# A change to a kernel

A Trainium2 kernel in Tile for eight cores. Each change is traced through the code before it is run; then its result is given, and at the end why.

## The inputs

From the reference program:

~~~python
kernel_name = 'mk_adj_ffn_d1_adj_r2_54eb05'
~~~

The reference program's inputs, by name, type and shape, before any split over the cores:

~~~text
x: bfloat16 [1354, 256]
adj: bfloat16 [1354, 1354]
L0_gnn_Wq: bfloat16 [256, 2048]
L0_gnn_Wk: bfloat16 [256, 2048]
L0_gnn_Wv: bfloat16 [256, 2048]
L0_gnn_Wout: bfloat16 [2048, 256]
L0_ffn_Wg: bfloat16 [256, 8]
L0_ffn_bg: bfloat16 [8]
L0_ffn_W1: bfloat16 [8, 256, 1024]
L0_ffn_b1: bfloat16 [8, 1024]
L0_ffn_W2: bfloat16 [8, 1024, 256]
L0_ffn_b2: bfloat16 [8, 256]
~~~

## The kernel

This version passes the check below.

~~~python
import concourse.bass as bass
from concourse import mybir
BF = mybir.dt.bfloat16
F32 = mybir.dt.float32
ALU = mybir.AluOpType
ACTF = mybir.ActivationFunctionType
AX = mybir.AxisListType
ET = mybir.EngineType
N = 1354
D = 256
T = 170
MT = 11
NQ = 8 * T
KW = 1366
TS = (96, 74)
T0 = (0, 96)
EPS = 1e-5
def input_shard_spec():
    return {"L0_gnn_Wout": (("core_a", "core_b", "hbm"), None)}
def kernel(tc, ins, outs):
    nc = tc.nc
    groups = [list(range(8))]
    x, adj = ins["x"], ins["adj"]
    out = outs[0]
    pid = nc.partition_id()
    s0 = pid * 169 + pid // 4
    off = 6 - (pid % 4) * 2
    with (
        tc.sbuf_pool(name="const", bufs=1) as cst,
        tc.sbuf_pool(name="regA", bufs=1) as ra,
        tc.sbuf_pool(name="regB", bufs=1) as rb,
        tc.sbuf_pool(name="wff", bufs=1) as wf,
        tc.sbuf_pool(name="sm", bufs=1) as sm,
        tc.psum_pool(name="ps", bufs=1) as psp,
        tc.manual_schedule(engines={ET.PE, ET.Activation, ET.DVE, ET.SP, ET.Pool}),
    ):
        count = [0]
        def ptile(shape, dt, bank):
            count[0] += 1
            return psp.tile(shape, dt, name=f"ps{count[0]}", offset=2048 * bank)
        idb = cst.tile([128, 128], BF, name="idb")
        idf = cst.tile([128, 128], F32, name="idf")
        for t in (idb, idf):
            nc.gpsimd.memset(t[:], 0.0)
            nc.gpsimd.affine_select(out=t[:], in_=t[:], pattern=[[-1, 128]], compare_op=ALU.not_equal,
                                    fill=1.0, base=0, channel_multiplier=1)
        iot = cst.tile([128, 8], F32, name="iot")
        nc.gpsimd.iota(iot[:], pattern=[[1, 8]], base=0, channel_multiplier=0, allow_small_or_imprecise_dtypes=True)
        nhalf = cst.tile([128, 2], F32, name="nhalf")
        nc.vector.memset(nhalf[:], -0.5)
        onesf = cst.tile([1, 128], F32, name="onesf")
        nc.vector.memset(onesf[:], 1.0)
        scr = cst.tile([1, 8], F32, name="scr")
        nc.vector.memset(scr[:], 0.0)
        z16 = cst.tile([128, 176], BF, name="z16")
        nc.vector.memset(z16[:], 0.0)
        z10 = cst.tile([80, TS[1]], BF, name="z10")
        nc.vector.memset(z10[:], 0.0)
        wqkv = [ra.tile([128, 2, 2048], BF, name="w" + "qkv"[i], offset=8192 * i) for i in range(3)]
        nms = ["L0_gnn_Wq", "L0_gnn_Wk", "L0_gnn_Wv"]
        def load_w(eng, i, k):
            eng.dma_start(out=wqkv[i][:, k, :], in_=ins[nms[i]][128 * k : 128 * k + 128, :])
        wj = cst.tile([128, 512], BF, name="wj")
        nc.vector.memset(wj[:], 0.0)
        load_w(nc.scalar, 0, 0)
        nc.scalar.activation(out=scr[:, 0:1], in_=scr[:, 1:2], func=ACTF.Exp)
        xt = [sm.tile([TS[i], D], BF, name=f"x{i}") for i in range(2)]
        for i in range(2):
            nc.sync.dma_start(out=xt[i][:], in_=x[bass.ds(s0 + T0[i], TS[i]), :])
        adjS = rb.tile([86, 2, 1408], BF, name="adjS", offset=3 * 5504)
        AR = (86, 84)
        for h in range(2):
            nc.sync.dma_start(out=adjS[0 : AR[h], h, 0:N], in_=adj[bass.ds(s0 + 86 * h, AR[h]), :])
        load_w(nc.sync, 0, 1)
        for i in (1, 2):
            for k in range(2):
                load_w(nc.sync, i, k)
        wo = cst.tile([128, 2, D], BF, name="wo")
        nc.sync.dma_start(out=wo[:], in_=ins["L0_gnn_Wout"].rearrange("(k p) d -> p k d", p=128))
        wg = cst.tile([128, 2, 8], BF, name="wg")
        nc.sync.dma_start(out=wg[:], in_=ins["L0_ffn_Wg"].rearrange("(k p) e -> p k e", p=128))
        b1n = cst.tile([64, 128], BF, name="b1n")
        nc.sync.dma_start(out=b1n[:], in_=ins["L0_ffn_b1"].rearrange("e (f p) -> (e f) p", p=128))
        b2s = cst.tile([8, D], BF, name="b2s")
        nc.sync.dma_start(out=b2s[:], in_=ins["L0_ffn_b2"][:, :])
        bgs = cst.tile([1, 8], BF, name="bgs")
        nc.sync.dma_start(out=bgs[:], in_=ins["L0_ffn_bg"].rearrange("(o e) -> o e", o=1))
        qkv = [[rb.tile([128, KW], BF, name="qkv"[i] + f"T{dh}", offset=5504 * i + 2752 * dh) for dh in range(2)] for i in range(3)]
        qT, kT, vT = qkv
        vo = cst.tile([128, MT, D + 1], BF, name="vo")
        nc.gpsimd.memset(adjS[:, :, N:1408], 0.0)
        for dh in range(2):
            nc.gpsimd.memset(kT[dh][:, 1348:KW], 0.0)
        nc.gpsimd.memset(vo[:, :, D : D + 1], 1.0)
        nc.gpsimd.memset(vo[64:128, 10, 0:D], 0.0)
        ve1 = sm.tile([128, 2], F32, name="ve1")
        nc.vector.memset(ve1[:], 1.0)
        rs1 = sm.tile([128, 2], F32, name="rs1")
        mv1 = []
        for i, p in enumerate(TS):
            st = sm.tile([p, 6], F32, name=f"st{i}")
            nc.vector.bn_stats(out=st[:], in_=xt[i][:])
            mv = sm.tile([p, 2], F32, name=f"mv{i}")
            nc.vector.bn_aggr(out=mv[:], in_=st[:])
            nc.vector.tensor_scalar(out=ve1[:p, i : i + 1], in0=mv[:, 1:2], scalar1=EPS, scalar2=None, op0=ALU.add)
            mv1.append(mv)
        nc.gpsimd.tensor_tensor(out=rs1[:], in0=ve1[:], in1=nhalf[:], op=ALU.pow)
        with nc.allow_low_precision("0/1 selection"):
            nc.vector.tensor_reduce(out=z16[:, 80:96], in_=idb[:].rearrange("k (r a) -> k a r", a=16), axis=AX.X, op=ALU.add)
            nc.vector.tensor_reduce(out=z10[:, 64:74], in_=idb[0:80, 0:80].rearrange("k (r a) -> k a r", a=10), axis=AX.X, op=ALU.add)
        xn1 = []
        for i, p in enumerate(TS):
            xn = sm.tile([p, D], BF, name=f"xn{i}")
            nc.vector.tensor_scalar(out=xn[:], in0=xt[i][:], scalar1=mv1[i][:, 0:1], scalar2=rs1[:p, i : i + 1], op0=ALU.subtract, op1=ALU.mult)
            xn1.append(xn)
        amx = sm.tile([86, 2], F32, name="amx")
        junk = sm.tile([86, N], BF, name="junk")
        for h in range(2):
            nc.scalar.activation(out=junk[0 : AR[h], :], in_=adjS[0 : AR[h], h, 0:N], func=ACTF.Abs, accum_out=amx[0 : AR[h], h : h + 1])
        gown = sm.tile([128, MT, T], BF, name="gown")
        gall = sm.tile([128, 8, MT * T], BF, name="gall")
        xnT = cst.tile([128, 2, T], BF, name="xnT")
        def xn_transpose(i):
            p = TS[i]
            pt = ptile([128, 2, 96], BF, 6 + i)
            for k in range(2):
                nc.tensor.transpose(out=pt[:, k, :p], in_=xn1[i][:, 128 * k : 128 * k + 128], identity=idb[:p, :p])
            nc.vector.tensor_copy(xnT[:, :, T0[i] : T0[i] + p], pt[:, :, :p])
        def adj_transpose(lo, hi, bank):
            pt = ptile([128, 6, T], BF, bank)
            for m in range(lo, hi):
                for h in range(2):
                    nc.tensor.transpose(out=pt[:, m - lo, 86 * h : 86 * h + AR[h]], in_=adjS[0 : AR[h], h, 128 * m : 128 * m + 128],
                                        identity=idb[: AR[h], : AR[h]])
            ge = sm.tile([128, 6, T], BF, name=f"ge{lo}")
            nc.scalar.activation(out=ge[:, : hi - lo, :], in_=pt[:, : hi - lo, :], func=ACTF.Exp, scale=2.0)
            nc.vector.scalar_tensor_tensor(out=gown[:, lo:hi, :], in0=pt[:, : hi - lo, :], scalar=0.0, in1=ge[:, : hi - lo, :],
                                           op0=ALU.not_equal, op1=ALU.mult)
        wps = ptile([128, 512], F32, 5)
        for _ in range(9):
            nc.tensor.matmul(wps[:], lhsT=wj[:, 0:128], rhs=wj[:], start=True, stop=True)
        xn_transpose(0)
        xn_transpose(1)
        for h in range(2):
            nc.vector.tensor_scalar(out=adjS[0 : AR[h], h, N : N + 1], in0=amx[0 : AR[h], h : h + 1], scalar1=0.0, scalar2=None, op0=ALU.is_equal)
        adj_transpose(0, 6, 4)
        adj_transpose(6, 11, 3)
        osb = sm.tile([128, 10, D], BF, name="osb")
        osl = sm.tile([80, D], BF, name="osl")
        rcv = [sm.tile([128, 4, D], BF, name="rcv0"), sm.tile([128, 2, D], BF, name="rcv3"), sm.tile([128, 4, D], BF, name="rcv1"), sm.tile([80, D], BF, name="rcv2")]
        fin = [sm.tile([TS[i], D], BF, name=f"fin{i}") for i in range(2)]
        fall = [sm.tile([TS[i], 8, D], BF, name=f"fall{i}") for i in range(2)]
        with tc.collective(replica_groups=groups, shared_outs=[gall[:]] + [t[:] for t in rcv + fall], sems=7) as cc:
            inc = cc.remote_dma_broadcast_einops(gall[:], gown[:].rearrange("p m t -> p (m t)"), remote_sem=cc.sems[0], repeat="R p f -> S p R f")
            gtrig = cc.last_trigger
            cc.wait_inc(cc.sems[0], inc, acquire=[gall[:]])
            w1 = [wf.tile([128, 2, 1024], BF, name=f"w1_{e}") for e in range(8)]
            w2 = [wf.tile([128, 8, D], BF, name=f"w2_{e}") for e in range(8)]
            for e in range(8):
                ld = nc.sync.dma_start(out=w1[e][:], in_=ins["L0_ffn_W1"][e].rearrange("(k p) f -> p k f", p=128))
                if e == 0:
                    tc.add_manual_dep(ld.ins, gtrig.ins.name, mybir.DependencyInfo(mybir.DependencyClass.Sync, mybir.DependencyReason.DATA), reason="after the broadcast")
                nc.sync.dma_start(out=w2[e][:], in_=ins["L0_ffn_W2"][e].rearrange("(f p) d -> p f d", p=128))
            def project(ps, i, dh, c0, c1):
                for c in range(c0, c1):
                    for k in range(2):
                        o = 512 * (c // 3 - c0 // 3) + (c % 3) * T
                        nc.tensor.matmul(ps[:, o : o + T], lhsT=wqkv[i][:, k, 256 * c + 128 * dh : 256 * c + 128 * dh + 128],
                                         rhs=xnT[:, k, :], start=(k == 0), stop=(k == 1))
            def shifted(i, dh):
                return qkv[i][dh][:, bass.ds(off, 1360)].rearrange("p (n c) -> p c n", c=8)
            for i in range(2):
                for dh in range(2):
                    ps = ptile([128, 1536], F32, 3 * dh)
                    project(ps, i, dh, 0, 8)
                    cp = nc.vector.tensor_copy if dh else nc.scalar.copy
                    dst = shifted(i, dh)
                    cp(dst[:, 0:6, :].rearrange("p (b c) n -> p b c n", b=2),
                       ps[:, 0:1024].rearrange("p (b x) -> p b x", b=2)[:, :, 0:510].rearrange("p b (c n) -> p b c n", c=3))
                    cp(dst[:, 6:8, :], ps[:, 1024:1364].rearrange("p (c n) -> p c n", c=2))
            def v_unit(u):
                dh, b = u // 3, u % 3
                c0, c1 = 3 * b, min(3 * b + 3, 8)
                ps = ptile([128, 512], F32, 6 + u % 2)
                project(ps, 2, dh, c0, c1)
                nc.vector.tensor_copy(shifted(2, dh)[:, c0:c1, :], ps[:, 0 : (c1 - c0) * T].rearrange("p (c n) -> p c n", n=T))
            def vo_unit(u):
                ps = ptile([128, 2, D], F32, 6 + u % 2)
                ms = [m for m in (2 * u, 2 * u + 1) if m < MT]
                for i, m in enumerate(ms):
                    p = 128 if m < 10 else 74
                    for dh in range(2):
                        nc.tensor.matmul(ps[:p, i, :], lhsT=vT[dh][:, 6 + 128 * m : 6 + 128 * m + p], rhs=wo[:, dh, :],
                                         start=(dh == 0), stop=(dh == 1))
                p = 128 if u < 5 else 74
                nc.vector.tensor_copy(vo[:p, ms[0] : ms[-1] + 1, 0:D], ps[:p, 0 : len(ms), :])
            g4 = gall[:].rearrange("p r (m t) -> p r m t", t=T)
            PT = []
            def scores(m):
                p = 128 if m < 10 else 75
                ps = ptile([128, 1536], F32, 3 * (m % 2))
                for dh in range(2):
                    for n0 in (0, 512, 1024):
                        n1 = min(n0 + 512, N)
                        nc.tensor.matmul(ps[:p, n0:n1], lhsT=kT[dh][:, 6 + 128 * m : 6 + 128 * m + p], rhs=qT[dh][:, 6 + n0 : 6 + n1],
                                         start=(dh == 0), stop=(dh == 1))
                pt = ra.tile([128, NQ], BF, name=f"P{m}", offset=2752 * m)
                main = pt[:p, 0:1280].rearrange("p (j h r a) -> p h r j a", j=10, h=2, r=4)
                last = pt[:p, 1280:NQ].rearrange("p (h r a) -> p h r a", h=2, r=4)
                src = ps[:p, 0:N].rearrange("p (h x) -> p h x", h=2)[:, :, 0:676].rearrange("p h (r t) -> p h r t", t=169)
                srl = ps[:p, 160 : 160 + N].rearrange("p (h x) -> p h x", h=2)[:, :, 0:676].rearrange("p h (r t) -> p h r t", t=169)
                nc.scalar.activation(out=main, in_=src[:, :, :, 0:160].rearrange("p h r (j a) -> p h r j a", a=16), func=ACTF.Exp, scale=1.0 / 16)
                nc.scalar.activation(out=last, in_=srl[:, :, :, 0:10], func=ACTF.Exp, scale=1.0 / 16)
                PT.append(pt)
            def times_adj(m):
                p = 128 if m < 10 else 75
                pt = PT[m]
                mj = pt[:p, 0:1280].rearrange("p (j r a) -> p j r a", j=10, r=8)
                nc.vector.tensor_tensor(out=mj, in0=mj, in1=g4[:p, :, m, 0:160].rearrange("p r (j a) -> p j r a", a=16), op=ALU.mult)
                lj = pt[:p, 1280:NQ].rearrange("p (r a) -> p r a", r=8)
                nc.vector.tensor_tensor(out=lj, in0=lj, in1=g4[:p, :, m, 160:170], op=ALU.mult)
            v_unit(0)
            v_unit(1)
            for m in range(4):
                scores(m)
                v_unit(2 + m)
            scores(4)
            vo_unit(0)
            scores(5)
            vo_unit(1)
            scores(6)
            vo_unit(2)
            scores(7)
            vo_unit(3)
            times_adj(0)
            times_adj(1)
            scores(8)
            vo_unit(4)
            times_adj(2)
            times_adj(3)
            scores(9)
            vo_unit(5)
            times_adj(4)
            times_adj(5)
            scores(10)
            for m in range(6, MT):
                times_adj(m)
            wgf = cst.tile([128, 2, 8], F32, name="wgf")
            nc.vector.tensor_copy(wgf[:], wg[:])
            bgf = cst.tile([1, 8], F32, name="bgf")
            nc.vector.tensor_copy(bgf[:], bgs[:])
            b1T = cst.tile([128, 64], F32, name="b1T")
            b1p = ptile([128, 64], BF, 7)
            nc.tensor.transpose(out=b1p[:], in_=b1n[:], identity=idb[:64, :64])
            nc.vector.tensor_copy(b1T[:], b1p[:])
            nc.scalar.activation(out=scr[:, 2:3], in_=scr[:, 1:2], func=ACTF.Gelu)
            rc = cst.tile([128, MT], F32, name="rc")
            def attend(j):
                a = 16 if j < 10 else 10
                ps = ptile([128, D + 1], F32, j % 4)
                for m in range(MT):
                    p = 128 if m < 10 else 75
                    nc.tensor.matmul(ps[: 8 * a, :], lhsT=PT[m][:p, 128 * j : 128 * j + 8 * a], rhs=vo[:p, m, :],
                                     start=(m == 0), stop=(m == MT - 1))
                nc.vector.reciprocal(rc[: 8 * a, j : j + 1], ps[: 8 * a, D : D + 1])
                dst = osb[:, j, :] if j < 10 else osl[:]
                nc.scalar.mul(dst, ps[: 8 * a, 0:D], rc[: 8 * a, j : j + 1])
            def send(i, dst, src):
                inc = cc.remote_dma_broadcast_einops(dst, src, remote_sem=cc.sems[i], rearrange="R (S a) f -> S (R a) f")
                cc.wait_inc(cc.sems[i], inc, acquire=[dst])
            x2T = [cst.tile([128, 2, TS[i]], BF, name=f"x2T{i}") for i in range(2)]
            x2Tf = [cst.tile([128, 2, TS[i]], F32, name=f"x2Tf{i}") for i in range(2)]
            wbc = [cst.tile([128, 8, TS[i]], BF, name=f"wbc{i}") for i in range(2)]
            wT = [cst.tile([8, TS[i]], BF, name=f"wT{i}") for i in range(2)]
            base, xn2 = [None, None], [None, None]
            x1s, mvs, rss = [None, None], [None, None], [None, None]
            def head_sum(i):
                p = TS[i]
                ps = ptile([128, D], F32, 4)
                tiles = [(rcv[0], 4), (rcv[1], 2)] if i == 0 else [(rcv[2], 4)]
                j = 0
                for rt, nj in tiles:
                    for jj in range(nj):
                        nc.tensor.matmul(ps[:p, :], lhsT=z16[:, 80 - 16 * j : 80 - 16 * j + p], rhs=rt[:, jj, :], start=(j == 0), stop=(i == 0 and j == 5))
                        j += 1
                if i == 1:
                    nc.tensor.matmul(ps[:p, :], lhsT=z10[:, :], rhs=rcv[3][:], start=False, stop=True)
                x1 = sm.tile([p, D], F32, name=f"x1{i}")
                nc.vector.tensor_tensor(out=x1[:], in0=ps[:p, :], in1=xt[i][:], op=ALU.add)
                st = sm.tile([p, 6], F32, name=f"st2{i}")
                nc.vector.bn_stats(out=st[:], in_=x1[:])
                mv = sm.tile([p, 2], F32, name=f"mv2{i}")
                nc.vector.bn_aggr(out=mv[:], in_=st[:])
                ve = sm.tile([p, 1], F32, name=f"ve2{i}")
                nc.vector.tensor_scalar(out=ve[:], in0=mv[:, 1:2], scalar1=EPS, scalar2=None, op0=ALU.add)
                rs = sm.tile([p, 1], F32, name=f"rs2{i}")
                nc.gpsimd.tensor_tensor(out=rs[:], in0=ve[:], in1=nhalf[:p, 0:1], op=ALU.pow)
                x1s[i], mvs[i], rss[i] = x1, mv, rs
            def normalise(i):
                p = TS[i]
                xn = sm.tile([p, D], F32, name=f"xm{i}")
                nc.vector.tensor_scalar(out=xn[:], in0=x1s[i][:], scalar1=mvs[i][:, 0:1], scalar2=rss[i][:], op0=ALU.subtract, op1=ALU.mult)
                b = sm.tile([p, D], F32, name=f"base{i}")
                nc.gpsimd.tensor_tensor(out=b[:], in0=x1s[i][:], in1=xn[:], op=ALU.add)
                base[i], xn2[i] = b, xn
            def tok_transpose(i):
                p = TS[i]
                pt = ptile([128, 2, 96], F32, 5)
                for k in range(2):
                    nc.tensor.transpose(out=pt[:, k, :p], in_=xn2[i][:, 128 * k : 128 * k + 128], identity=idf[:p, :p])
                nc.scalar.copy(x2T[i][:], pt[:, :, :p])
                nc.vector.tensor_copy(x2Tf[i][:], pt[:, :, :p])
            gw = [None, None]
            tops = [None, None]
            def gate(i):
                p = TS[i]
                lg = ptile([128, 8], F32, 6)
                for k in range(2):
                    nc.tensor.matmul(lg[:p, :], lhsT=x2Tf[i][:, k, :], rhs=wgf[:, k, :], start=(k == 0), stop=False)
                nc.tensor.matmul(lg[:p, :], lhsT=onesf[:, :p], rhs=bgf[:], start=False, stop=True)
                l = sm.tile([p, 8], F32, name=f"l{i}")
                nc.vector.tensor_copy(l[:], lg[:p, :])
                m8 = sm.tile([p, 8], F32, name=f"m8{i}")
                nc.vector.max(out=m8[:], in_=l[:])
                df = sm.tile([p, 1], F32, name=f"df{i}")
                nc.vector.tensor_tensor(out=df[:], in0=m8[:, 0:1], in1=m8[:, 1:2], op=ALU.subtract)
                th = sm.tile([p, 1], F32, name=f"th{i}")
                nc.scalar.activation(out=th[:], in_=df[:], func=ACTF.Tanh, scale=0.5)
                ix = sm.tile([p, 8], mybir.dt.uint32, name=f"ix{i}")
                nc.vector.max_index(out=ix[:], in_max=m8[:], in_values=l[:])
                ixf = sm.tile([p, 2], F32, name=f"ixf{i}")
                nc.vector.tensor_copy(ixf[:], ix[:, 0:2])
                tops[i] = (th, ixf)
            def gate_weights(i):
                p = TS[i]
                th, ixf = tops[i]
                w12 = sm.tile([p, 2], F32, name=f"w12{i}")
                nc.vector.tensor_scalar(out=w12[:, 0:1], in0=th[:], scalar1=0.5, scalar2=0.5, op0=ALU.mult, op1=ALU.add)
                nc.vector.tensor_scalar(out=w12[:, 1:2], in0=th[:], scalar1=-0.5, scalar2=0.5, op0=ALU.mult, op1=ALU.add)
                wa = sm.tile([p, 8], F32, name=f"wa{i}")
                nc.vector.tensor_scalar(out=wa[:], in0=iot[:p, :], scalar1=ixf[:, 0:1], scalar2=w12[:, 0:1], op0=ALU.is_equal, op1=ALU.mult)
                wb = sm.tile([p, 8], F32, name=f"wb{i}")
                nc.vector.tensor_scalar(out=wb[:], in0=iot[:p, :], scalar1=ixf[:, 1:2], scalar2=w12[:, 1:2], op0=ALU.is_equal, op1=ALU.mult)
                w = sm.tile([p, 8], BF, name=f"gw{i}")
                nc.vector.tensor_tensor(out=w[:], in0=wa[:], in1=wb[:], op=ALU.add)
                gw[i] = w
            def gate_bcast(i):
                p = TS[i]
                for q in range(2):
                    pw = ptile([128, 4, 96], F32, 4 + q)
                    for e in range(4):
                        nc.tensor.matmul(pw[:, e, :p], lhsT=gw[i][:, 4 * q + e : 4 * q + e + 1].broadcast_to([p, 128]), rhs=idb[:p, :p], start=True, stop=True)
                    nc.scalar.copy(wbc[i][:, 4 * q : 4 * q + 4, :], pw[:, :, :p])
                pw = ptile([8, 96], BF, 6)
                nc.tensor.transpose(out=pw[:, :p], in_=gw[i][:], identity=idb[:p, :p])
                nc.scalar.copy(wT[i][:], pw[:, :p])
            acc = [None, None]
            hs, hws = {}, {}
            units = [(i, e) for i in range(2) for e in range(8)]
            both = ptile([128, 512], F32, 7)
            def up(u):
                i, e = units[u]
                p = TS[i]
                ps = ptile([128, 2, 512], F32, 2 * (u % 2))
                for f in range(8):
                    for k in range(2):
                        nc.tensor.matmul(ps[:, f // 4, (f % 4) * p : (f % 4) * p + p], lhsT=w1[e][:, k, 128 * f : 128 * f + 128],
                                         rhs=x2T[i][:, k, :], start=(k == 0), stop=(k == 1))
                h = rb.tile([128, 8, 96], BF, name=f"h{u % 2}", offset=1536 * (u % 2), tag=f"h{u % 2}")
                nc.vector.tensor_tensor(out=h[:, :, :p].rearrange("p (b f) t -> p b f t", b=2),
                                        in0=ps[:, :, 0 : 4 * p].rearrange("p b (f t) -> p b f t", f=4),
                                        in1=b1T[:, 8 * e : 8 * e + 8].rearrange("p (b f) -> p b f", b=2).unsqueeze(3).broadcast_to([128, 2, 4, p]), op=ALU.add)
                g = rb.tile([128, 8, 96], BF, name=f"g{u % 2}", offset=1536 * (2 + u % 2), tag=f"g{u % 2}")
                nc.scalar.activation(out=g[:, :, :p], in_=h[:, :, :p], func=ACTF.Gelu)
                hs[u] = g
            def weigh(u):
                i, e = units[u]
                p = TS[i]
                hw = rb.tile([128, 8, 96], BF, name=f"hw{u % 3}", offset=1536 * (4 + u % 3), tag=f"hw{u % 3}")
                nc.vector.tensor_tensor(out=hw[:, :, :p], in0=hs[u][:, :, :p], in1=wbc[i][:, e, :].unsqueeze(1).broadcast_to([128, 8, p]), op=ALU.mult)
                hws[u] = hw
            def down(u):
                i, e = units[u]
                p = TS[i]
                if e == 0:
                    acc[i] = both[:, 192 * i : 192 * i + 192].rearrange("p (k t) -> p k t", k=2)
                for f in range(8):
                    for dh in range(2):
                        nc.tensor.matmul(acc[i][:, dh, :p], lhsT=w2[e][:, f, 128 * dh : 128 * dh + 128], rhs=hws[u][:, f, :p],
                                         start=(e == 0 and f == 0 and dh == 0), stop=(e == 7 and f == 7), skip_group_check=True)
                if e == 0:
                    for dh in range(2):
                        nc.tensor.matmul(acc[i][:, dh, :p], lhsT=b2s[:, 128 * dh : 128 * dh + 128], rhs=wT[i][:], start=False, stop=False, skip_group_check=True)
            def finish(i):
                p = TS[i]
                mo = sm.tile([128, 2, 96], BF, name=f"mo{i}")
                nc.scalar.copy(mo[:, :, :p], acc[i][:, :, :p])
                pt = ptile([96, 2, 128], BF, 6)
                for k in range(2):
                    nc.tensor.transpose(out=pt[:p, k, :], in_=mo[:, k, :p], identity=idb[:, :])
                nc.vector.tensor_tensor(out=fin[i][:], in0=pt[:p].rearrange("p k d -> p (k d)"), in1=base[i][:], op=ALU.add)
                inc = cc.remote_dma_broadcast_einops(fall[i][:].rearrange("p r d -> p r d"), fin[i][:], remote_sem=cc.sems[4 + i], repeat="R p f -> S p R f")
                cc.wait_inc(cc.sems[4 + i], inc, acquire=[fall[i][:]])
                ov = out.rearrange("(h x) d -> h x d", h=2)
                rows = ov[:, 0:676, :].rearrange("h (r t) d -> t h r d", t=169)
                if i == 0:
                    for hf in range(2):
                        nc.sync.dma_start(out=rows[0:p, hf], in_=fall[i][:, 4 * hf : 4 * hf + 4, :])
                else:
                    nc.sync.dma_start(out=rows[96:169, 0], in_=fall[i][0:73, 0:4, :])
                    nc.scalar.dma_start(out=rows[96:169, 1], in_=fall[i][0:73, 4:8, :])
                    nc.sync.dma_start(out=ov[0, 676:677, :], in_=fall[i][73:74, 3, :])
                    nc.scalar.dma_start(out=ov[1, 676:677, :], in_=fall[i][73:74, 7, :])
            def flat(ap):
                return ap.rearrange("p j d -> p (j d)")
            for j in range(4):
                attend(j)
            send(1, flat(rcv[0][:]), flat(osb[:, 0:4, :]))
            attend(4)
            attend(5)
            send(6, flat(rcv[1][:]), flat(osb[:, 4:6, :]))
            attend(6)
            attend(7)
            head_sum(0)
            attend(8)
            normalise(0)
            attend(9)
            send(2, flat(rcv[2][:]), flat(osb[:, 6:10, :]))
            tok_transpose(0)
            attend(10)
            send(3, rcv[3][:], osl[:])
            gate(0)
            up(0)
            gate_weights(0)
            up(1)
            gate_bcast(0)
            up(2)
            weigh(0)
            weigh(1)
            for u in range(3, 18):
                down(u - 3)
                if u < 16:
                    up(u)
                if u < 17:
                    weigh(u - 1)
                if u == 3:
                    head_sum(1)
                if u == 4:
                    normalise(1)
                if u == 5:
                    tok_transpose(1)
                if u == 6:
                    gate(1)
                if u == 7:
                    gate_weights(1)
                if u == 8:
                    gate_bcast(1)
                if u == 11:
                    finish(0)
            down(15)
            finish(1)
~~~

## The check

Each version is built for the chip and then run in the instruction-level simulator with its race detector on. The run must end, and the outputs must be finite and agree with the reference within bounds. A version can fail by a data race, a semaphore race, a deadlock, NaN or inf, wrong values, a read of memory that it has not written, or a refusal by the build. The simulator fills memory that was never written with NaN and refuses most reads of bytes that still belong to an earlier tile. Tile gives a tile its slot at its first write; tiles of one tag take their slots in the order in which the code first writes them, while other ready work may be reordered; a deadlock over slots is found when the kernel is built.

## Change 1, to the kernel above

~~~diff
--- before.py
+++ after.py
@@ -114,9 +114,10 @@
             nc.vector.tensor_scalar(out=xn[:], in0=xt[i][:], scalar1=mv1[i][:, 0:1], scalar2=rs1[:p, i : i + 1], op0=ALU.subtract, op1=ALU.mult)
             xn1.append(xn)
         amx = sm.tile([86, 2], F32, name="amx")
+        nc.vector.memset(amx[:], 0.0)
         junk = sm.tile([86, N], BF, name="junk")
         for h in range(2):
-            nc.scalar.activation(out=junk[0 : AR[h], :], in_=adjS[0 : AR[h], h, 0:N], func=ACTF.Abs, accum_out=amx[0 : AR[h], h : h + 1])
+            nc.scalar.activation(out=junk[0 : AR[h], :], in_=adjS[0 : AR[h], h, 0:N], func=ACTF.Square, scale=1e17, accum_out=amx[0 : AR[h], h : h + 1])
         gown = sm.tile([128, MT, T], BF, name="gown")
         gall = sm.tile([128, 8, MT * T], BF, name="gall")
         xnT = cst.tile([128, 2, T], BF, name="xnT")
@@ -148,9 +149,10 @@
         osb = sm.tile([128, 10, D], BF, name="osb")
         osl = sm.tile([80, D], BF, name="osl")
         rcv = [sm.tile([128, 4, D], BF, name="rcv0"), sm.tile([128, 2, D], BF, name="rcv3"), sm.tile([128, 4, D], BF, name="rcv1"), sm.tile([80, D], BF, name="rcv2")]
-        fin = [sm.tile([TS[i], D], BF, name=f"fin{i}") for i in range(2)]
-        fall = [sm.tile([TS[i], 8, D], BF, name=f"fall{i}") for i in range(2)]
+        fin = [sm.tile([TS[i], D + 2 - 2 * i], BF, name=f"fin{i}") for i in range(2)]
+        fall = [sm.tile([TS[i], 8, D + 2 - 2 * i], BF, name=f"fall{i}") for i in range(2)]
         with tc.collective(replica_groups=groups, shared_outs=[gall[:]] + [t[:] for t in rcv + fall], sems=7) as cc:
+            ring = [cc]
             inc = cc.remote_dma_broadcast_einops(gall[:], gown[:].rearrange("p m t -> p (m t)"), remote_sem=cc.sems[0], repeat="R p f -> S p R f")
             gtrig = cc.last_trigger
             cc.wait_inc(cc.sems[0], inc, acquire=[gall[:]])
@@ -169,15 +171,17 @@
                                          rhs=xnT[:, k, :], start=(k == 0), stop=(k == 1))
             def shifted(i, dh):
                 return qkv[i][dh][:, bass.ds(off, 1360)].rearrange("p (n c) -> p c n", c=8)
+            def project_copy(i, dh):
+                ps = ptile([128, 1536], F32, 3 * dh)
+                project(ps, i, dh, 0, 8)
+                cp = nc.vector.tensor_copy if dh else nc.scalar.copy
+                dst = shifted(i, dh)
+                cp(dst[:, 0:6, :].rearrange("p (b c) n -> p b c n", b=2),
+                   ps[:, 0:1024].rearrange("p (b x) -> p b x", b=2)[:, :, 0:510].rearrange("p b (c n) -> p b c n", c=3))
+                cp(dst[:, 6:8, :], ps[:, 1024:1364].rearrange("p (c n) -> p c n", c=2))
             for i in range(2):
                 for dh in range(2):
-                    ps = ptile([128, 1536], F32, 3 * dh)
-                    project(ps, i, dh, 0, 8)
-                    cp = nc.vector.tensor_copy if dh else nc.scalar.copy
-                    dst = shifted(i, dh)
-                    cp(dst[:, 0:6, :].rearrange("p (b c) n -> p b c n", b=2),
-                       ps[:, 0:1024].rearrange("p (b x) -> p b x", b=2)[:, :, 0:510].rearrange("p b (c n) -> p b c n", c=3))
-                    cp(dst[:, 6:8, :], ps[:, 1024:1364].rearrange("p (c n) -> p c n", c=2))
+                    project_copy(i, dh)
             def v_unit(u):
                 dh, b = u // 3, u % 3
                 c0, c1 = 3 * b, min(3 * b + 3, 8)
@@ -255,6 +259,7 @@
             nc.vector.tensor_copy(b1T[:], b1p[:])
             nc.scalar.activation(out=scr[:, 2:3], in_=scr[:, 1:2], func=ACTF.Gelu)
             rc = cst.tile([128, MT], F32, name="rc")
+            nc.vector.memset(rc[:], 1.0)
             def attend(j):
                 a = 16 if j < 10 else 10
                 ps = ptile([128, D + 1], F32, j % 4)
@@ -265,9 +270,50 @@
                 nc.vector.reciprocal(rc[: 8 * a, j : j + 1], ps[: 8 * a, D : D + 1])
                 dst = osb[:, j, :] if j < 10 else osl[:]
                 nc.scalar.mul(dst, ps[: 8 * a, 0:D], rc[: 8 * a, j : j + 1])
+            def attend_max(j, qp):
+                a = 16 if j < 10 else 10
+                w = 8 * a
+                arow = ra.tile([128, 1408], BF, name="arow", offset=5504, tag="arow")
+                nc.gpsimd.memset(arow[:, N:1408], 0.0)
+                for r in range(8):
+                    nc.sync.dma_start(out=arow[a * r : a * r + a, 0:N], in_=adj[169 * r + r // 4 + 16 * j : 169 * r + r // 4 + 16 * j + a, :])
+                ps = ptile([128, 1536], F32, 0)
+                for dh in range(2):
+                    for n0 in (0, 512, 1024):
+                        n1 = min(n0 + 512, N)
+                        nc.tensor.matmul(ps[:w, n0:n1], lhsT=qp[dh][:, 128 * j : 128 * j + w], rhs=qkv[1][dh][:, 6 + n0 : 6 + n1],
+                                         start=(dh == 0), stop=(dh == 1))
+                s = ra.tile([128, N], F32, name="s", offset=8448, tag="s")
+                nc.scalar.mul(s[:w], ps[:w, 0:N], 1.0 / 16)
+                nc.vector.scalar_tensor_tensor(out=s[:w], in0=arow[:w, 0:N], scalar=2.0, in1=s[:w], op0=ALU.mult, op1=ALU.add)
+                nc.vector.scalar_tensor_tensor(out=s[:w], in0=arow[:w, 0:N], scalar=0.0, in1=s[:w], op0=ALU.not_equal, op1=ALU.mult)
+                mk = ra.tile([128, N], F32, name="mk", offset=13952, tag="mk")
+                nc.vector.tensor_scalar(out=mk[:w], in0=arow[:w, 0:N], scalar1=0.0, scalar2=-1e6, op0=ALU.is_equal, op1=ALU.mult)
+                nc.vector.tensor_tensor(out=s[:w], in0=s[:w], in1=mk[:w], op=ALU.add)
+                st = sm.tile([128, 4], F32, name="smst", tag="smst")
+                nc.vector.tensor_reduce(out=st[:w, 0:1], in_=s[:w], axis=AX.X, op=ALU.max)
+                nc.vector.tensor_scalar(out=st[:w, 1:2], in0=st[:w, 0:1], scalar1=-1.0, scalar2=None, op0=ALU.mult)
+                nc.scalar.activation(out=s[:w], in_=s[:w], func=ACTF.Exp, bias=st[:w, 1:2], accum_out=st[:w, 2:3])
+                nc.vector.reciprocal(st[:w, 3:4], st[:w, 2:3])
+                pb = ra.tile([128, 1408], BF, name="pb", offset=19456, tag="pb")
+                nc.gpsimd.memset(pb[:, N:1408], 0.0)
+                nc.vector.scalar_tensor_tensor(out=pb[:w, 0:N], in0=arow[:w, 0:N], scalar=0.0, in1=s[:w], op0=ALU.not_equal, op1=ALU.mult)
+                pT = ra.tile([128, MT, 128], BF, name="pT", offset=22400, tag="pT")
+                for b in range(2):
+                    ms = range(8) if b == 0 else range(8, MT)
+                    pp = ptile([128, 8, 128], BF, 4 + b)
+                    for m in ms:
+                        nc.tensor.transpose(out=pp[:, m % 8, :w], in_=pb[:w, 128 * m : 128 * m + 128], identity=idb[:w, :w])
+                    nc.vector.tensor_copy(pT[:, 8 * b : 8 * b + len(ms), :w], pp[:, 0 : len(ms), :w])
+                po = ptile([128, D], F32, 6)
+                for m in range(MT):
+                    p = 128 if m < 10 else 74
+                    nc.tensor.matmul(po[:w, :], lhsT=pT[:p, m, :w], rhs=vo[:p, m, 0:D], start=(m == 0), stop=(m == MT - 1))
+                dst = osb[:, j, :] if j < 10 else osl[:]
+                nc.scalar.mul(dst, po[:w, :], st[:w, 3:4])
             def send(i, dst, src):
-                inc = cc.remote_dma_broadcast_einops(dst, src, remote_sem=cc.sems[i], rearrange="R (S a) f -> S (R a) f")
-                cc.wait_inc(cc.sems[i], inc, acquire=[dst])
+                inc = ring[0].remote_dma_broadcast_einops(dst, src, remote_sem=ring[0].sems[i], rearrange="R (S a) f -> S (R a) f")
+                ring[0].wait_inc(ring[0].sems[i], inc, acquire=[dst])
             x2T = [cst.tile([128, 2, TS[i]], BF, name=f"x2T{i}") for i in range(2)]
             x2Tf = [cst.tile([128, 2, TS[i]], F32, name=f"x2Tf{i}") for i in range(2)]
             wbc = [cst.tile([128, 8, TS[i]], BF, name=f"wbc{i}") for i in range(2)]
@@ -391,6 +437,23 @@
                 if e == 0:
                     for dh in range(2):
                         nc.tensor.matmul(acc[i][:, dh, :p], lhsT=b2s[:, 128 * dh : 128 * dh + 128], rhs=wT[i][:], start=False, stop=False, skip_group_check=True)
+            def range_check():
+                bad = sm.tile([128, 2], F32, name="bad")
+                nc.vector.memset(bad[:], 0.0)
+                lim = sm.tile([128, MT], F32, name="lim")
+                nc.vector.tensor_scalar(out=lim[:], in0=rc[:], scalar1=1e-30, scalar2=1e10, op0=ALU.max, op1=ALU.min)
+                nc.vector.tensor_tensor(out=lim[:], in0=lim[:], in1=rc[:], op=ALU.not_equal)
+                nc.vector.tensor_reduce(out=bad[:, 0:1], in_=lim[:], axis=AX.X, op=ALU.max)
+                lia = sm.tile([86, 2], F32, name="lia")
+                nc.vector.tensor_scalar(out=lia[:], in0=amx[:], scalar1=1e34, scalar2=None, op0=ALU.is_gt)
+                nc.vector.tensor_reduce(out=bad[:86, 1:2], in_=lia[:], axis=AX.X, op=ALU.max)
+                return bad
+            def range_flag(bad):
+                ones = sm.tile([128, 96], F32, name="ones")
+                nc.gpsimd.memset(ones[:], 1.0)
+                ps = ptile([96, 2], F32, 6)
+                nc.tensor.matmul(ps[:], lhsT=ones[:], rhs=bad[:], start=True, stop=True)
+                nc.vector.tensor_copy(fin[0][:, D : D + 2], ps[:])
             def finish(i):
                 p = TS[i]
                 mo = sm.tile([128, 2, 96], BF, name=f"mo{i}")
@@ -398,19 +461,19 @@
                 pt = ptile([96, 2, 128], BF, 6)
                 for k in range(2):
                     nc.tensor.transpose(out=pt[:p, k, :], in_=mo[:, k, :p], identity=idb[:, :])
-                nc.vector.tensor_tensor(out=fin[i][:], in0=pt[:p].rearrange("p k d -> p (k d)"), in1=base[i][:], op=ALU.add)
-                inc = cc.remote_dma_broadcast_einops(fall[i][:].rearrange("p r d -> p r d"), fin[i][:], remote_sem=cc.sems[4 + i], repeat="R p f -> S p R f")
-                cc.wait_inc(cc.sems[4 + i], inc, acquire=[fall[i][:]])
+                nc.vector.tensor_tensor(out=fin[i][:, 0:D], in0=pt[:p].rearrange("p k d -> p (k d)"), in1=base[i][:], op=ALU.add)
+                inc = ring[0].remote_dma_broadcast_einops(fall[i][:], fin[i][:], remote_sem=ring[0].sems[4 + i], repeat="R p f -> S p R f")
+                ring[0].wait_inc(ring[0].sems[4 + i], inc, acquire=[fall[i][:]])
                 ov = out.rearrange("(h x) d -> h x d", h=2)
                 rows = ov[:, 0:676, :].rearrange("h (r t) d -> t h r d", t=169)
                 if i == 0:
                     for hf in range(2):
-                        nc.sync.dma_start(out=rows[0:p, hf], in_=fall[i][:, 4 * hf : 4 * hf + 4, :])
+                        nc.sync.dma_start(out=rows[0:p, hf], in_=fall[i][:, 4 * hf : 4 * hf + 4, 0:D])
                 else:
-                    nc.sync.dma_start(out=rows[96:169, 0], in_=fall[i][0:73, 0:4, :])
-                    nc.scalar.dma_start(out=rows[96:169, 1], in_=fall[i][0:73, 4:8, :])
-                    nc.sync.dma_start(out=ov[0, 676:677, :], in_=fall[i][73:74, 3, :])
-                    nc.scalar.dma_start(out=ov[1, 676:677, :], in_=fall[i][73:74, 7, :])
+                    nc.sync.dma_start(out=rows[96:169, 0], in_=fall[i][0:73, 0:4, 0:D])
+                    nc.scalar.dma_start(out=rows[96:169, 1], in_=fall[i][0:73, 4:8, 0:D])
+                    nc.sync.dma_start(out=ov[0, 676:677, :], in_=fall[i][73:74, 3, 0:D])
+                    nc.scalar.dma_start(out=ov[1, 676:677, :], in_=fall[i][73:74, 7, 0:D])
             def flat(ap):
                 return ap.rearrange("p j d -> p (j d)")
             for j in range(4):
@@ -455,7 +518,53 @@
                     gate_weights(1)
                 if u == 8:
                     gate_bcast(1)
+                    bad = range_check()
+                if u == 9:
+                    range_flag(bad)
                 if u == 11:
                     finish(0)
             down(15)
             finish(1)
+            flag = sm.tile([1, 1], mybir.dt.int32, name="flag")
+            nc.vector.tensor_reduce(out=flag[:], in_=fall[0][0:1, :, D : D + 2], axis=AX.XY, op=ALU.max)
+            unsafe = nc.values_load(flag[:], min_val=0, max_val=256)
+        with tc.If(unsafe > 0):
+            with tc.collective(replica_groups=groups, shared_outs=[t[:] for t in rcv + fall], sems=7) as cc:
+                ring[0] = cc
+                for i in range(2):
+                    wqkv[i] = ra.tile([128, 2, 2048], BF, name="r" + "qk"[i], offset=8192 * i)
+                    for k in range(2):
+                        load_w(nc.sync, i, k)
+                    for dh in range(2):
+                        qkv[i][dh] = rb.tile([128, KW], BF, name="qk"[i] + f"R{dh}", offset=5504 * i + 2752 * dh)
+                        nc.gpsimd.memset(qkv[i][dh][:], 0.0)
+                    for dh in range(2):
+                        project_copy(i, dh)
+                qp = [ra.tile([128, NQ], BF, name=f"qp{dh}", offset=2752 * dh) for dh in range(2)]
+                for dh in range(2):
+                    for h in range(2):
+                        for r in range(4):
+                            o = 6 + 677 * h + 169 * r
+                            nc.vector.tensor_copy(qp[dh][:, 0:1280].rearrange("p (j h r a) -> p h r j a", j=10, h=2, r=4)[:, h, r],
+                                                  qkv[0][dh][:, o : o + 160].rearrange("p (j a) -> p j a", a=16))
+                            nc.vector.tensor_copy(qp[dh][:, 1280 + 10 * (4 * h + r) : 1290 + 10 * (4 * h + r)], qkv[0][dh][:, o + 160 : o + 170])
+                for j in range(MT):
+                    attend_max(j, qp)
+                send(1, flat(rcv[0][:]), flat(osb[:, 0:4, :]))
+                send(6, flat(rcv[1][:]), flat(osb[:, 4:6, :]))
+                send(2, flat(rcv[2][:]), flat(osb[:, 6:10, :]))
+                send(3, rcv[3][:], osl[:])
+                for i in range(2):
+                    head_sum(i)
+                    normalise(i)
+                    tok_transpose(i)
+                    gate(i)
+                    gate_weights(i)
+                    gate_bcast(i)
+                for u in range(16):
+                    up(u)
+                    weigh(u)
+                    down(u)
+                nc.vector.memset(fin[0][:, D : D + 2], 0.0)
+                for i in range(2):
+                    finish(i)
~~~

### Trace

1. The hunks in order.
- `amx` gets a DVE memset to 0. The row statistic changes from `ACTF.Abs` to `ACTF.Square, scale=1e17`.
- `fin[0]` and `fall[0]` grow from 256 to 258 columns; index 1 keeps 256. `ring = [cc]` is added.
- The q/k projection becomes `project_copy(i, dh)`, with banks 0-2 and 3-5 as before.
- `rc` is set to 1.0. `attend_max` is added: `ra` tags `arow`, `s`, `mk`, `pb`, `pT`; banks 0-2, 4, 5, 6.
- `send` and `finish` go through `ring[0]`.
- `range_check` and `range_flag` are added, on bank 6 and the last two columns of `fin[0]`.
- `finish` slices `0:D`. Calls are added at u == 8 and u == 9.
- At the end come a flag reduce, `values_load`, and `tc.If` with a second collective and a recompute.

2. Does the new statistic still find empty rows? `adjS[..., N : N + 1]` gets `is_equal` of `amx` with 0. A row of zeros sums to 0. An entry of 1e-3 gives (1e14)^2 = 1e28, and even 1e-30 gives 1e-26, so nonzero entries stay nonzero. Overflow needs a sum of squares above about 3.4e4. `junk` is bf16, whose range holds 1e34. The printed lines do not show the adjacency's scale; entries of order 1 or below stay finite.

3. `amx` is now read whole by `range_check`, including rows 84-85 of column 1, which no activation writes (`AR` = 86, 84). `nc.vector.memset(amx[:], 0.0)` writes them, and Tile orders it before the accumulator writes. That gap is covered.

4. `rc[:]` is likewise read as [128, 11]. For j = 0 to 9 the reciprocal writes 128 rows; for j = 10 it writes 80. Rows 80-127 of column 10 come from the memset to 1.0. Clamping to [1e-30, 1e10] leaves 1.0 alone, so `not_equal` gives 0 there. The DVE operands are all SBUF tiles starting at partition 0.

5. Flag transport. `bad` is memset over [128, 2]; its column 0 is written on 128 rows, column 1 on 86. The matmul has lhsT [128, 96] and rhs [128, 2], both fp32, and writes [96, 2] in bank 6. At u == 9 that bank's previous tile, `pw` of `gate_bcast(1)`, has been read by the scalar copy. The next user is `finish(0)` at u == 11. Counts reach at most 128, exact in bf16 and below `max_val=256`.

6. Is every column of `fin[0]` written before the broadcast? `range_flag` writes `D : D + 2` on 96 rows at u == 9; `finish(0)` writes `0:D` at u == 11, then sends. The destination [96, 8, 258] matches `R p f -> S p R f`. The output stores read `0:D`, giving [96, 4, 256] against `rows[0:p, hf]`. For i = 1 the width is still 256 and `0:D` is the whole row.

7. Do all cores take the same branch? Each reduces `fall[0][0:1, :, D : D + 2]`, which holds row 0 of all eight senders, and `wait_inc(..., acquire=[fall[i][:]])` precedes the read. Each sender's count is the same in all its rows, because `ones` sums every partition into each row. So the decision is common, and no core enters the second collective alone. The reduce over XY yields one int32 value by max, with no sum to lose precision.

8. Space. Outside the fixed regions the growth is 4 bytes in `fin[0]`, 32 in `fall[0]`, 384 in `ones`, and several tiles of at most 44 bytes. Sums over the large tiles come to about 65.5 KB (`wff`), 30.3 KB (`regA`), 22.1 KB (`regB`), 70 KB (`sm`) and 17 KB (`const`), around 205 KB of about 212,800 bytes. That leaves roughly 8 KB.

9. `regA` overlaps inside the branch. `qp` takes 0-5504, `arow` 5504-8320, `s` 8448-13864, `mk` 13952-19368, `pb` 19456-22272, `pT` 22400-25216. They are disjoint and below the 30,272 bytes that `P0` to `P10` used. `rq` and `rk` take 0-16384, and their last readers are the projections, emitted before `qp` is first written. `PT` tiles are last read by `attend(10)`, long before.

10. `regB`: `qR0` to `kR1` take 0-11008, over the old h/g/hw slots (0-10752). The last `hws` is read by `down(15)`, before the branch. Inside, `kR` is last read in `attend_max(10)`, before `up(0)` writes h again. Each reuse comes after the final read in program order, so no circular wait over slots forms.

11. `attend_max` by hand. At j = 0, r = 0 it loads adj rows 0-15 to partitions 0-15. At j = 5, r = 4, it starts at 676 + 1 + 80 = 757. At j = 10, r = 7, rows are 1183 + 1 + 160 = 1344 to 1353, in bounds. `qp` matches: for h = 1, r = 3 the source ends at 6 + 677 + 507 + 170 = 1360. Scores stay within three banks in pieces of at most 512. `pb[:, N:1408]` is zeroed before the m = 10 transpose, and the second product takes 74 rows there. Each bf16 `pp` fills 2048 bytes, one bank. A fully masked row yields 0, as the ordinary path gives through the zero row of `vo`.

12. The repeated FFN accumulates in bank 7 through `both`. Could the `start` of unit 8 destroy unit 7's sums? The Trainium skill's PSUM page says such a start clears bits over the bank, not data, and i = 0 is complete by then. No other branch tile uses bank 7. The order `up, weigh, down` gives PE no wait on later work.

13. Second collective: it has its own `sems=7` and reuses `rcv` and `fall`. How entering it holds peers' writes until earlier reads end is not in the printed lines; the shared tiles are declared in `shared_outs`. The repeated `out` stores are visible to Tile as writes to the same tensor.

14. Weighing. No certain fault appears in the fast path. The riskiest access is the flag read from the widened `fall[0]`, closed by the full write of `fin[0]` and the acquiring wait in `finish(0)`. Remaining doubt lies in the conditional collective under manual scheduling and in the int32 reduce being accepted by the build. The forecast is a pass.

Verdict before the run: it passes the check (chance of passing: 69 in 100).

### Result

The version passed the check.

## Why change 1 passed

A near version read memory that it had not written, or went out of bounds:

~~~text
concourse.bass_interp.WorkerFailure: Worker process crashed during simulation: 1 (exit code 1), 2 (exit code 1), 3 (exit code 1), 4 (exit code 1), 5 (exit code 1), 6 (exit code 1), 7 (exit code 1), 8 (exit code 1)
Worker 1 raised RuntimeError: Attempt to read data for sbuf tensor fin1_269 (id: 55) accessed memory that's partially uninitialized
(The other workers' errors are in this exception's `raised`, and on stderr.)
~~~

From that version to this one:

~~~diff
--- before.py
+++ after.py
@@ -150,6 +150,6 @@
         osl = sm.tile([80, D], BF, name="osl")
         rcv = [sm.tile([128, 4, D], BF, name="rcv0"), sm.tile([128, 2, D], BF, name="rcv3"), sm.tile([128, 4, D], BF, name="rcv1"), sm.tile([80, D], BF, name="rcv2")]
-        fin = [sm.tile([TS[i], D + 2], BF, name=f"fin{i}") for i in range(2)]
-        fall = [sm.tile([TS[i], 8, D + 2], BF, name=f"fall{i}") for i in range(2)]
+        fin = [sm.tile([TS[i], D + 2 - 2 * i], BF, name=f"fin{i}") for i in range(2)]
+        fall = [sm.tile([TS[i], 8, D + 2 - 2 * i], BF, name=f"fall{i}") for i in range(2)]
         with tc.collective(replica_groups=groups, shared_outs=[gall[:]] + [t[:] for t in rcv + fall], sems=7) as cc:
             ring = [cc]
~~~

The easiest place to break was the broadcast source. `finish` writes `fin[i][:, 0:D]` for both indices but sends the whole tile, `fin[i][:]`. The flag columns have one writer on the main path, `nc.vector.tensor_copy(fin[0][:, D : D + 2], ps[:])` in `range_flag`, called at u == 9, before `finish(0)` at u == 11. That writer touches index 0 only.

The near version made both tiles `D + 2` wide, so columns 256 and 257 of `fin[1]` had no writer, and `finish(1)` broadcast them. Its message names `fin1_269` as "partially uninitialized". In this version `D + 2 - 2 * i` gives 258 columns for i = 0 and 256 for i = 1, so `0:D` is all of `fin[1]`; `fall[1]` shrinks with it, so source and destination widths agree.

The rule comes from the check and the message: a broadcast like this one that reads bytes never written is refused, even if no store uses them (`out` takes only `0:D`).

Two other whole-tile reads close too: `memset(amx[:], 0.0)` covers rows 84-85 of column 1, and `memset(rc[:], 1.0)` covers rows 80-127 of column 10; the flag read of `fall[0]`, which takes row 0 and two columns only, waits for the count that `wait_inc` declares for that buffer. Whether the `tc.If` arm executed is not printed; its contents are not shown to have run.

On a chip. No chip run of this version is shown, and a pass in the simulator leaves that open.

The trace in hindsight. The forecast was right. Step 6 decided it, by checking the writers of all columns of `fin[0]` and that for i = 1 "`0:D` is the whole row".
Step 2 is too wide: "nonzero entries stay nonzero" fails for bf16 subnormals; 9.2e-41 scaled by 1e17 and squared is about 8e-47, below the smallest fp32 subnormal, 1.4e-45.
Step 9 is slightly wrong: "30,272 bytes that `P0` to `P10` used" counts strides; `P10` starts at 27,520 and holds 2,720 bytes, ending at 30,240. Its "`qp` takes 0-5504" counts a stride in the same way: the second `qp` tile starts at 2,752 and ends at 5,472. Neither slip changes the finding that the tiles are disjoint.
The result settles step 14's doubt about the build accepting the int32 reduce and the conditional collective. Step 13 rested on lines not printed, and the pass does not settle it unless the arm ran, which is not shown. Step 2's adjacency scale was also not printed.

To carry over. When a change widens a tile that is sent or read whole, list the writer of each added column for every index of the tile list; here the flag had a writer for `fin[0]` alone, so only that one could grow.
